# A change to a kernel

A Trainium2 kernel in Tile for eight cores. Each change is traced through the code before it is run; then its result is given, and at the end why.

## The inputs

From the reference program:

~~~python
kernel_name = 'mk_macaron_d1_jaxref_r4_ffece8'
~~~

The reference program's inputs, by name, type and shape, before any split over the cores:

~~~text
L0_attn_x: bfloat16 [1, 4096, 256]
L0_attn_w_in_local: bfloat16 [768, 256]
L0_attn_b_in_local: bfloat16 [768]
L0_attn_w_out_local: bfloat16 [256, 256]
L0_attn_b_out_local: bfloat16 [256]
L0_attn_w_in_global: bfloat16 [768, 256]
L0_attn_b_in_global: bfloat16 [768]
L0_attn_w_out_global: bfloat16 [256, 256]
L0_attn_b_out_global: bfloat16 [256]
L0_ffn_gate_weight: bfloat16 [32, 256]
L0_ffn_e_score_correction_bias: bfloat16 [32]
L0_ffn_experts_gate_up: bfloat16 [32, 256, 256]
L0_ffn_experts_down: bfloat16 [32, 256, 128]
L0_ffn_shared_gate_w: bfloat16 [256, 256]
L0_ffn_shared_up_w: bfloat16 [256, 256]
L0_ffn_shared_down_w: bfloat16 [256, 256]
~~~

## The kernel

This version passes the check below.

~~~python
from concourse import mybir, library_config
import concourse.bass as bass
from concourse.masks import make_identity
BF = mybir.dt.bfloat16
F16 = mybir.dt.float16
F32 = mybir.dt.float32
ALU = mybir.AluOpType
ACTF = mybir.ActivationFunctionType
AXX = mybir.AxisListType.X
PE = mybir.EngineType.PE
POOL = mybir.EngineType.Pool
ACTE = mybir.EngineType.Activation
DVE = mybir.EngineType.DVE
AX = ("core_a", "core_b", "hbm")
GROUP = [list(range(8))]
NEG = -3.0e38
BIG = 1.0e30
NP = 17
def input_shard_spec():
    return {"L0_attn_x": (None, AX, None)}
class K:
    pass
class Norm:
    def __init__(self, k, x):
        self.k, self.x = k, x
        self.hi = k.wk.tile([128, 2, 256], F16, name="ln_hi", tag="ln_hi", bufs=3)
        self.st = k.wk.tile([128, 2, 6], F32, name="ln_st", bufs=3)
        self.mv = k.wk.tile([128, 2, 2], F32, name="ln_mv", bufs=3)
        self.rs = k.wk.tile([128, 2, 2], F32, name="ln_rs", bufs=3)
    def stat(self, t):
        self.k.nc.vector.bn_stats(self.st[:, t, :], self.x[:, t, :])
    def scale(self, lo=0, hi=2):
        nc, mv = self.k.nc, self.mv
        for t in range(lo, hi):
            nc.vector.bn_aggr(mv[:, t, :], self.st[:, t, :])
        nc.vector.tensor_scalar(mv[:, lo:hi, 1:2], mv[:, lo:hi, 1:2], 1e-5, None, ALU.add)
        nc.gpsimd.tensor_tensor(self.rs[:, lo:hi, 0:1], mv[:, lo:hi, 1:2], self.k.mhalf[:, lo:hi].unsqueeze(2), ALU.pow)
    def apply(self, t):
        self.k.nc.vector.tensor_scalar(self.hi[:, t, :], self.x[:, t, :], self.mv[:, t, 0:1], self.rs[:, t, 0:1],
                                       ALU.subtract, ALU.mult)
    def apply_act(self, t):
        self.k.nc.scalar.activation(self.hi[:, t, :], self.x[:, t, :], ACTF.Identity, bias=self.rs[:, t, 1:2], scale=self.rs[:, t, 0:1])
    def neg(self):
        self.k.nc.vector.scalar_tensor_tensor(self.rs[:, :, 1:2], self.mv[:, :, 0:1], -1.0, self.rs[:, :, 0:1], ALU.mult, ALU.mult)
    def shift(self, apply=False):
        if apply:
            for t in range(2):
                self.apply_act(t)
                yield
        self.full = []
        for t in range(2):
            f = self.k.wk.tile([128, 256], F32, name="ln_full", bufs=4)
            self.k.nc.scalar.activation(f[:], self.x[:, t, :], ACTF.Identity, bias=self.rs[:, t, 1:2], scale=self.rs[:, t, 0:1])
            self.full.append(f)
            yield
    def wide(self):
        self.full = []
        for t in range(2):
            f = self.k.wk.tile([128, 256], F32, name="ln_full", bufs=4)
            self.k.nc.vector.tensor_scalar(f[:], self.x[:, t, :], self.mv[:, t, 0:1], self.rs[:, t, 0:1], ALU.subtract, ALU.mult)
            self.full.append(f)
    def low(self):
        self.lo = self.k.wk.tile([128, 2, 256], F16, name="ln_lo", bufs=2)
        for t in range(2):
            self.k.nc.vector.tensor_sub(self.lo[:, t, :], self.full[t][:], self.hi[:, t, :])
            yield
    def gen(self, stats=True):
        if stats:
            for t in range(2):
                self.stat(t)
                yield
        self.scale()
        yield
        yield
        for t in range(2):
            self.apply(t)
            yield
    def run(self):
        for _ in self.gen():
            pass
        return self.hi
def drain(g):
    for _ in g:
        pass
def to_T(k, src, name, bufs=2, act=False, tag="a"):
    nc = k.nc
    dst = k.wk.tile([128, 2, 256], F16, name=name, bufs=bufs)
    ps = k.ps.tile([128, 2, 256], F16, name="ps_t", tag=tag, bufs=3)
    for t in range(2):
        for c in range(2):
            nc.tensor.transpose(ps[:, c, t * 128:(t + 1) * 128], src[:, t, c * 128:(c + 1) * 128], k.ident[:])
    (nc.scalar.copy if act else nc.vector.tensor_copy)(dst[:], ps[:])
    return dst
def router(k, hiT, lo, name):
    nc, wk = k.nc, k.wk
    v = nc.vector
    loT = to_T(k, lo, "loT", act=True)
    yield
    lg = k.ps.tile([128, 2, 32], F32, name="ps_lg", tag="a", bufs=3)
    for t in range(2):
        n = 0
        for src in (hiT, loT):
            for c in range(2):
                nc.tensor.matmul(lg[:, t, :], src[:, c, t * 128:(t + 1) * 128], k.gw[:, c, :], start=(n == 0), stop=(n == 3))
                n += 1
    th = wk.tile([128, 2, 32], F32, name="r_th", bufs=2)
    nc.scalar.activation(th[:], lg[:], ACTF.Tanh, scale=0.5)
    s = wk.tile([128, 2, 32], F32, name="r_s", bufs=2)
    nc.scalar.activation(s[:], th[:], ACTF.Copy, bias=0.5, scale=0.5)
    yield
    f = wk.tile([128, 2, 32], F32, name="r_f", bufs=2)
    v.scalar_tensor_tensor(f[:], th[:], 0.5, k.rb[:], ALU.mult, ALU.add)
    yield
    f4 = f[:].rearrange("p t (g j) -> p t g j", j=4)
    gm = wk.tile([128, 2, 8], F32, name="r_gm", bufs=2)
    v.tensor_reduce(gm[:], f4, AXX, ALU.max)
    yield
    g8 = wk.tile([128, 2, 8], F32, name="r_g8", bufs=2)
    for t in range(2):
        v.max(g8[:, t, :], gm[:, t, :])
    yield
    v.memset(g8[:, :, 4:8], NEG)
    yield
    g2 = wk.tile([128, 2, 8], F32, name="r_g2", bufs=2)
    for t in range(2):
        v.match_replace(g2[:, t, :], g8[:, t, :], gm[:, t, :], BIG)
    yield
    fm = wk.tile([128, 2, 32], F32, name="r_fm", bufs=2)
    v.scalar_tensor_tensor(fm[:].rearrange("p t (g j) -> p t g j", j=4), g2[:].unsqueeze(3).to_broadcast([128, 2, 8, 4]),
                           0.1 * BIG, f4, ALU.is_ge, ALU.mult)
    yield
    t8 = wk.tile([128, 2, 8], F32, name="r_t8", bufs=2)
    for t in range(2):
        v.max(t8[:, t, :], fm[:, t, :])
    yield
    v.memset(t8[:, :, 6:8], NEG)
    yield
    f2 = wk.tile([128, 2, 32], F32, name="r_f2", bufs=2)
    for t in range(2):
        v.match_replace(f2[:, t, :], t8[:, t, :], fm[:, t, :], BIG)
    yield
    tw = wk.tile([128, 2, 32], F32, name="r_tw", bufs=2)
    v.scalar_tensor_tensor(tw[:], f2[:], 0.1 * BIG, s[:], ALU.is_ge, ALU.mult)
    yield
    sm = wk.tile([128, 2], F32, name="r_sm", bufs=2)
    v.tensor_reduce(sm[:], tw[:], AXX, ALU.add)
    yield
    v.tensor_scalar(sm[:], sm[:], 1e-20, None, ALU.add)
    yield
    v.reciprocal(sm[:], sm[:])
    yield
    c = wk.tile([128, 2, 32], F16, name="r_c", bufs=2)
    v.scalar_tensor_tensor(c[:], tw[:], 2.5, sm[:].unsqueeze(2).to_broadcast([128, 2, 32]), ALU.mult, ALU.mult)
    k.c[name] = c
def weights_row(k, c, name):
    nc, wk = k.nc, k.wk
    ps = k.ps.tile([32, 256], F16, name="ps_c", tag="a", bufs=3)
    for t in range(2):
        nc.tensor.transpose(ps[:, t * 128:(t + 1) * 128], c[:, t, :], k.ident[:])
    cT = wk.tile([32, 256], F16, name="r_cT", bufs=2)
    nc.vector.tensor_copy(cT[:], ps[:])
    row = wk.tile([1, 32 * 256], F16, name="r_row", bufs=1)
    k.rowq.dma_start(out=row[:].rearrange("o (e t) -> o e t", e=32), in_=cT[:])
    k.row[name] = row
def spread(k, name, lo, hi):
    cb = k.cb.setdefault(name, [])
    for n in range(lo, hi):
        t = k.wk.tile([128, 4, 256], F16, name="f_cb", bufs=10)
        k.nc.gpsimd.partition_broadcast(t[:], k.row[name][0:1, n * 1024:(n + 1) * 1024])
        cb.append(t)
def tick(k, n, jobs=None):
    jobs = k.jobs if jobs is None else jobs
    while jobs and n:
        try:
            next(jobs[0])
            n -= 1
        except StopIteration:
            jobs.pop(0)
class Half:
    def __init__(self, k, name):
        self.k, self.name, self.m = k, name, {}
        self.y = None
    def gu(self, p, hiT, ahead):
        k = self.k
        nc = k.nc
        g = k.ps.tile([128, 2, 256], F32, name="ps_g", tag="g", bufs=3)
        u = k.ps.tile([128, 2, 256], F32, name="ps_u", tag="g", bufs=3)
        for o, r in ((g, 0), (u, 1)):
            for i in range(2):
                for c in range(2):
                    if p == 0:
                        w = (k.sg if r == 0 else k.su)[:, c, i * 128:(i + 1) * 128]
                    else:
                        b = (2 * p - 2 + i) * 256 + r * 128
                        w = k.gT[:, c, b:b + 128]
                    nc.tensor.matmul(o[:, i, :], w, hiT[:, c, :], start=(c == 0), stop=(c == 1))
        ahead()
        sg = k.wk.tile([128, 2, 256], F16, name="f_sg", bufs=3)
        nc.scalar.activation(sg[:], g[:], ACTF.Silu)
        tick(k, 1, k.ajobs)
        m = k.wk.tile([128, 2, 256], F16, name="f_m", bufs=22)
        nc.vector.tensor_tensor(m[:], u[:], sg[:], ALU.mult)
        tick(k, 3)
        self.m[p] = m
    def scale(self, p):
        k = self.k
        if p == 0:
            return self.m[p]
        h = self.m[p]
        e = 2 * p - 2
        k.nc.vector.tensor_tensor(h[:], h[:], k.cb[self.name][e // 4][:, e % 4:e % 4 + 2, :], ALU.mult)
        tick(k, 1)
        return h
    def down(self, ps):
        k = self.k
        if self.y is None:
            self.y = [k.ps.tile([128, 256], F32, name=f"ps_y{t}", tag="yo"[t], bufs=1) for t in range(2)]
        hs = {p: self.m[p] for p in ps}
        for t in range(2):
            for p in ps:
                for i in range(2):
                    w = k.sd[:, i, :] if p == 0 else k.dT[:, (2 * p - 2 + i) * 256:(2 * p - 1 + i) * 256]
                    k.nc.tensor.matmul(self.y[t][:], hs[p][:, i, t * 128:(t + 1) * 128], w,
                                       start=(p == 0 and i == 0), stop=(p == NP - 1 and i == 1))
    def residual(self, x, dt, name, ts=(0, 1)):
        if ts[0] == 0:
            self.r = self.k.sb.tile([128, 2, 256], dt, name=name)
        r = self.r
        for t in ts:
            self.k.nc.vector.scalar_tensor_tensor(r[:, t, :], self.y[t][:], 0.5, x[:, t, :], ALU.mult, ALU.add)
        return r
def moe(k, hiT, events, names):
    H = [Half(k, names[0]), Half(k, names[1])]
    end = 2 * NP - 1
    plan = {8: [0]}
    nxt = 1
    for n in range(13, end):
        cap = nxt + 2 if nxt < NP else min(n - 1, NP + 3 * (n - 20) // 4, end - 7)
        plan[n] = []
        while nxt < (min(cap, NP) if nxt < NP else cap):
            plan[n].append(nxt)
            nxt += 1
    plan[end] = list(range(nxt, end + 1))
    order = list(range(2 * NP))
    for n in range(2 * NP):
        def ahead():
            must = max(plan.get(n + 1, []) + plan.get(n, []) + [-1])
            c = 0
            while order and order[0] < n and (order[0] <= must or (n > 21 and c < 1)):
                q = order.pop(0)
                H[q // NP].scale(q % NP)
                c += 1
        H[n // NP].gu(n % NP, hiT[n // NP], ahead)
        if n == 2 * NP - 1:
            H[1].scale(NP - 1)
        for ev in events.get(n, ()):
            ev(H)
        for h in range(2):
            ps = [q % NP for q in plan.get(n, []) if q // NP == h]
            if ps:
                H[h].down(ps)
            if NP - 1 in ps and h == 0:
                for ev in events["A"]:
                    ev(H)
    return H
class Local:
    def __init__(self, k, xT, tag):
        self.k, self.xT, self.tag = k, xT, tag
        self.qk, self.d, self.PT, self.S, self.mx = ([None] * 4 for _ in range(5))
    def bank(self, shape, dt, name, tag="a"):
        return self.k.ps.tile(shape, dt, name=name, tag=tag, bufs=3)
    def proj(self, ms, dve=(), tag="a"):
        k, nc = self.k, self.k.nc
        for m in ms:
            p = self.bank([128, 256], F32, "ps_qk", tag)
            for c in range(2):
                nc.tensor.matmul(p[:], k.wil[:, c, m * 128:(m + 1) * 128], self.xT[:, c, :], start=(c == 0), stop=(c == 1))
            o = k.wk.tile([128, 256], F16, name=f"a_qk{m}", bufs=2)
            if m in dve:
                nc.vector.tensor_scalar(o[:], p[:], k.bl[:, m:m + 1], None, ALU.add)
            else:
                nc.scalar.activation(o[:], p[:], ACTF.Identity, bias=k.bl[:, m:m + 1])
            self.qk[m] = o
    def values(self):
        k, nc = self.k, self.k.nc
        p = self.bank([128, 2, 256], F32, "ps_v")
        for t in range(2):
            for c in range(2):
                nc.tensor.matmul(p[:, t, :], self.xT[:, c, t * 128:(t + 1) * 128], k.wil[:, c, 512:768], start=(c == 0), stop=(c == 1))
        self.v = k.wk.tile([128, 2, 256], F16, name="a_v", bufs=2)
        nc.scalar.copy(self.v[:], p[:])
    def scores(self, r, now=True):
        k, nc = self.k, self.k.nc
        S = self.bank([128, 4, 64], F32, "ps_S")
        for t in range(2):
            for j in range(2):
                for i in range(2):
                    tok = slice(t * 128 + 64 * i, t * 128 + 64 * i + 64)
                    nc.tensor.matmul(S[64 * i:64 * i + 64, 2 * t + j, :], self.qk[j][32 * r:32 * r + 32, tok],
                                     self.qk[2 + j][32 * r:32 * r + 32, tok], start=True, stop=True, skip_group_check=True)
        self.S[r] = S
        if now:
            self.top(r)
            self.diff(r)
    def top(self, r):
        k, nc = self.k, self.k.nc
        self.mx[r] = k.wk.tile([128, 4], F32, name="a_mx", bufs=4)
        nc.vector.tensor_reduce(self.mx[r][:], self.S[r][:], AXX, ALU.max)
    def diff(self, r):
        k, nc = self.k, self.k.nc
        S, mx = self.S[r], self.mx[r]
        d = k.wk.tile([128, 4, 64], F32, name="a_d", bufs=6)
        nc.vector.tensor_tensor(d[:], S[:], mx[:].unsqueeze(2).to_broadcast([128, 4, 64]), ALU.subtract)
        self.d[r] = d
    def probs(self, r):
        k, nc = self.k, self.k.nc
        e = k.wk.tile([128, 4, 64], F16, name="a_e", bufs=4)
        nc.scalar.activation(e[:], self.d[r][:], ACTF.Exp, scale=32 ** -0.5)
        self.d[r] = e
    def flip(self, r):
        k, nc = self.k, self.k.nc
        pt = self.bank([128, 4, 64], F16, "ps_PT")
        for n in range(4):
            for i in range(2):
                sl = slice(64 * i, 64 * i + 64)
                nc.tensor.transpose(pt[sl, n, :], self.d[r][sl, n, :], k.ident[sl, sl])
        o = k.wk.tile([128, 4, 64], F16, name="a_PT", bufs=8)
        nc.scalar.copy(o[:], pt[:])
        self.PT[r] = o
    def mix(self, i):
        k, nc = self.k, self.k.nc
        if i == 0:
            self.aoT = k.wk.tile([128, 2, 2, 2, 64], F16, name="a_oT", bufs=2)
        if True:
            sl = slice(64 * i, 64 * i + 64)
            b = self.bank([128, 2, 4, 64], F32, "ps_av")
            for r in range(4):
                ro = slice(32 * r, 32 * r + 32)
                nc.tensor.matmul(b[ro, 1, :, :], k.ones[sl, :], self.PT[r][sl, :, :], start=True, stop=True, skip_group_check=True)
            for r in range(4):
                ro = slice(32 * r, 32 * r + 32)
                for t in range(2):
                    for j in range(2):
                        a = 4 * j + r
                        nc.tensor.matmul(b[ro, 0, 2 * t + j, :], self.v[sl, t, a * 32:a * 32 + 32], self.PT[r][sl, 2 * t + j, :],
                                         start=True, stop=True, skip_group_check=True)
            rc = k.wk.tile([128, 4, 64], F32, name="a_rc", bufs=2)
            nc.vector.reciprocal(rc[:], b[:, 1, :, :])
            nc.vector.tensor_tensor(self.aoT[:, :, :, i, :].rearrange("p j t q -> p t j q"),
                                    b[:, 0, :, :].rearrange("p (t j) q -> p t j q", j=2),
                                    rc[:].rearrange("p (t j) q -> p t j q", j=2), ALU.mult)
    def out(self):
        k, nc = self.k, self.k.nc
        self.o = k.ps.tile([128, 2, 256], F32, name="ps_o", tag=self.tag, bufs=1)
        for t in range(2):
            for j in range(2):
                nc.tensor.matmul(self.o[:, t, :], self.aoT[:, j, t, :, :].rearrange("p i q -> p (i q)"), k.wol[:, j, :],
                                 start=(t == 0 and j == 0), stop=False, skip_group_check=True)
    def finish(self, half, g, x1, name, norm):
        k, nc = self.k, self.k.nc
        for t in range(2):
            tt = 2 * half + t
            nc.tensor.matmul(self.o[:, t, :], k.ind2[:, tt * 128:(tt + 1) * 128], g[:], start=False, stop=True, skip_group_check=True)
        for t in range(2):
            nc.vector.tensor_add(norm.x[:, t, :], self.o[:, t, :], x1[:, t, :])
        for t in range(2):
            norm.stat(t)
def segment_means(k, hi, half):
    nc = k.nc
    p = k.ps.tile([128, 2, 2, 2], F32, name="ps_gm", tag="a", bufs=3)
    for t in range(2):
        for c in range(2):
            nc.tensor.matmul(p[:, c, t, :], hi[:, t, c * 128:(c + 1) * 128], k.ind[:], start=True, stop=True, skip_group_check=True)
    nc.vector.tensor_copy(k.mine[:].rearrange("p (c s) -> p c s", c=2)[:, :, 4 * half:4 * half + 4],
                          p[:].rearrange("p c t s -> p c (t s)"))
def global_attention(k):
    nc, sb, wk = k.nc, k.sb, k.wk
    def bank(shape, dt, name):
        return k.ps.tile(shape, dt, name=name, tag="g", bufs=3)
    m2 = k.mine[:].rearrange("p (c s) -> p c s", c=2)
    mT = sb.tile([128, 2, 64], F16, name="g_mT")
    nc.vector.tensor_copy(mT[:].rearrange("p c (r s) -> p c r s", r=8), k.every[:].rearrange("p r (c s) -> p c r s", c=2))
    pk = bank([128, 2, 72], F32, "ps_gk")
    for m in range(2):
        for c in range(2):
            nc.tensor.matmul(pk[:, m, 0:8], k.wig[:, c, m * 128:(m + 1) * 128], m2[:, c, :], start=(c == 0), stop=(c == 1))
    for m in range(2):
        for c in range(2):
            nc.tensor.matmul(pk[:, m, 8:72], k.wig[:, c, 256 + m * 128:256 + (m + 1) * 128], mT[:, c, :], start=(c == 0), stop=(c == 1))
    yield
    for m in range(2):
        nc.vector.tensor_scalar(k.gq[:, m, 0:8], pk[:, m, 0:8], k.bg[:, m:m + 1], 0.125, ALU.add, ALU.mult)
    kk = sb.tile([128, 2, 64], F16, name="g_k")
    nc.vector.tensor_tensor(kk[:], pk[:, :, 8:72], k.bg[:, 2:4].unsqueeze(2).to_broadcast([128, 2, 64]), ALU.add)
    S = bank([128, 64], F32, "ps_gS")
    for a in range(4):
        m, sl = a // 2, slice(64 * (a % 2), 64 * (a % 2) + 64)
        nc.tensor.matmul(S[32 * a:32 * a + 32, :], k.gq[sl, m, :], kk[sl, m, :], start=True, stop=True, skip_group_check=True)
    yield
    mx = wk.tile([128, 1], F32, name="g_mx")
    nc.vector.tensor_reduce(mx[:], S[:], AXX, ALU.max, negate=True)
    pv = bank([64, 256], F32, "ps_gv")
    for c in range(2):
        nc.tensor.matmul(pv[:], mT[:, c, :], k.wig[:, c, 512:768], start=(c == 0), stop=(c == 1))
    e = wk.tile([128, 64], F32, name="g_e")
    sm = wk.tile([128, 1], F32, name="g_sm")
    nc.scalar.activation(e[:], S[:], ACTF.Exp, bias=mx[:], accum_out=sm[:])
    yield
    rc = wk.tile([128, 1], F32, name="g_rc")
    nc.vector.reciprocal(rc[:], sm[:])
    e2 = wk.tile([128, 64], F16, name="g_e2")
    nc.vector.tensor_scalar(e2[:], e[:], rc[:], None, ALU.mult)
    pp = bank([64, 128], F16, "ps_gP")
    nc.tensor.transpose(pp[:], e2[:], k.ident[:])
    v = sb.tile([64, 256], F16, name="g_v")
    nc.scalar.copy(v[:], pv[:])
    yield
    PT = wk.tile([64, 128], F16, name="g_PT")
    nc.vector.tensor_copy(PT[:], pp[:])
    po = bank([128, 2, 8], F32, "ps_go")
    for a in range(4):
        nc.tensor.matmul(po[64 * (a % 2):64 * (a % 2) + 64, a // 2, :], v[:, a * 64:a * 64 + 64], PT[:, 32 * a:32 * a + 8],
                         start=True, stop=True, skip_group_check=True)
    yield
    o = wk.tile([128, 2, 8], F16, name="g_o")
    nc.vector.tensor_copy(o[:], po[:])
    pg = bank([8, 256], F32, "ps_gg")
    for m in range(2):
        nc.tensor.matmul(pg[:], o[:, m, :], k.wog[:, m, :], start=(m == 0), stop=(m == 1))
    yield
    g = wk.tile([8, 256], F16, name="g_g")
    nc.vector.tensor_add(g[:], pg[:], k.bo[:])
    k.g = g
def kernel(tc, ins, outs):
    nc = tc.nc
    k = K()
    k.nc, k.tc = nc, tc
    k.row, k.cb, k.c = {}, {}, {}
    k.jobs, k.ajobs = [], []
    out = outs[0]
    I = {n[3:]: a for n, a in ins.items()}
    with tc.sbuf_pool(name="cst", bufs=1) as cst, tc.sbuf_pool(name="sb", bufs=1) as k.sb, \
            tc.sbuf_pool(name="wk", bufs=1) as k.wk, tc.psum_pool(name="ps", bufs=1) as k.ps, \
            tc.manual_schedule(engines={PE, POOL, ACTE, DVE}):
        x0 = []
        for h in range(2):
            t = cst.tile([128, 2, 256], BF, name=f"x0{h}")
            (nc.sync, nc.scalar)[h].dma_start(out=t[:], in_=I["attn_x"][0, h * 256:(h + 1) * 256, :].rearrange("(t p) h -> p t h", p=128))
            x0.append(t)
        nc.scalar.preload_act_table_set("silu_and_others")
        k.ident = cst.tile([128, 128], F16, name="ident")
        make_identity(nc, k.ident[:])
        k.mhalf = cst.tile([128, 2], F32, name="mhalf")
        nc.gpsimd.memset(k.mhalf[:], -0.5)
        rbb = cst.tile([128, 32], BF, name="rbb")
        nc.scalar.dma_start(out=rbb[:], in_=I["ffn_e_score_correction_bias"][:].partition_broadcast(128))
        def wT(name, ap, rows, cols):
            t = cst.tile([128, cols // 128, rows], BF, name=name)
            nc.sync.dma_start_transpose(out=t[:], in_=ap)
            return t
        k.sg = wT("sgw", I["ffn_shared_gate_w"][:], 256, 256)
        k.su = wT("suw", I["ffn_shared_up_w"][:], 256, 256)
        k.gw = wT("gw", I["ffn_gate_weight"][:], 32, 256)
        k.gT = cst.tile([128, 2, 32 * 256], BF, name="gT")
        k.dT = cst.tile([128, 32 * 256], BF, name="dT")
        gf = I["ffn_experts_gate_up"][:].rearrange("e r h -> (e r) h")
        df = I["ffn_experts_down"][:].rearrange("e h i -> (e h) i")
        def load(kind, e0, n):
            a, b = e0 * 256, (e0 + n) * 256
            if kind == "g":
                nc.sync.dma_start_transpose(out=k.gT[:, :, a:b], in_=gf[a:b, :])
            else:
                nc.sync.dma_start_transpose(out=k.dT[:, a:b].unsqueeze(1), in_=df[a:b, :])
        for e0, n in ((0, 2), (2, 2), (4, 4), (8, 4)):
            load("g", e0, n)
        k.sd = wT("sdw", I["ffn_shared_down_w"][:], 256, 256)
        load("g", 12, 4)
        load("g", 16, 4)
        load("d", 0, 8)
        load("g", 20, 4)
        load("d", 8, 8)
        load("g", 24, 4)
        load("g", 28, 4)
        load("d", 16, 8)
        load("d", 24, 8)
        k.wil = wT("wil", I["attn_w_in_local"][:], 768, 256)
        k.wol = wT("wol", I["attn_w_out_local"][:], 256, 256)
        k.wig = wT("wig", I["attn_w_in_global"][:], 768, 256)
        k.wog = wT("wog", I["attn_w_out_global"][:], 256, 256)
        k.gq = cst.tile([128, 2, 32], F16, name="g_q")
        k.ind2 = cst.tile([8, 512], F16, name="ind2")
        k.ind = cst.tile([128, 2], F16, name="ind")
        k.ones = cst.tile([128, 32], F16, name="ones")
        k.rb = cst.tile([128, 2, 32], F32, name="rb")
        k.mine = k.sb.tile([128, 16], F16, name="g_mine")
        k.every = k.sb.tile([128, 8, 16], F16, name="g_every")
        nc.gpsimd.memset(k.ind2[:], 1.0)
        nc.gpsimd.affine_select(out=k.ind2[:], in_=k.ind2[:], compare_op=ALU.is_ge, fill=0.0, base=0, pattern=[[1, 512]], channel_multiplier=-64)
        nc.gpsimd.affine_select(out=k.ind2[:], in_=k.ind2[:], compare_op=ALU.is_ge, fill=0.0, base=63, pattern=[[-1, 512]], channel_multiplier=64)
        N = {"a": Norm(k, x0[0]), "b": Norm(k, x0[1])}
        N["a"].run()
        hiT = [to_T(k, N["a"].hi, "hiT"), None]
        N["a"].neg()
        drain(N["a"].shift())
        N["b"].run()
        N["b"].neg()
        nc.gpsimd.load_library(library_config.all_libraries[10])
        nc.gpsimd.memset(k.gq[:], 0.0)
        nc.gpsimd.memset(k.ones[:], 1.0)
        nc.gpsimd.memset(k.ind[:], 0.0)
        for i in range(2):
            nc.gpsimd.memset(k.ind[64 * i:64 * i + 64, i:i + 1], 1.0 / 64)
        blb = cst.tile([128, 2, 6], BF, name="blb")
        for n, nm in enumerate(("attn_b_in_local", "attn_b_in_global")):
            nc.sync.dma_start(out=blb[:, n, :], in_=I[nm][:].rearrange("(m p) -> p m", p=128))
        bob = cst.tile([8, 2, 256], BF, name="bo2")
        nc.sync.dma_start(out=bob[:, 0, :], in_=I["attn_b_out_local"][:].partition_broadcast(8))
        nc.sync.dma_start(out=bob[:, 1, :], in_=I["attn_b_out_global"][:].partition_broadcast(8))
        def biases():
            blf = cst.tile([128, 2, 6], F32, name="blf")
            nc.vector.tensor_copy(blf[:], blb[:])
            k.bl, k.bg = blf[:, 0, :], blf[:, 1, :]
        def out_bias(H):
            k.bo = cst.tile([8, 256], F32, name="bo")
            vb = cst.tile([128, 2, 2, 8], BF, name="vb")
            nc.vector.tensor_copy(vb[:], blb[:, :, 4:6].unsqueeze(3).to_broadcast([128, 2, 2, 8]))
            p = k.ps.tile([8, 256], F32, name="ps_vb", tag="a", bufs=3)
            for n, w in enumerate((k.wol, k.wog)):
                for j in range(2):
                    nc.tensor.matmul(p[:], vb[:, n, j, :], w[:, j, :], start=(n == 0 and j == 0), stop=(n == 1 and j == 1))
            nc.vector.tensor_add(k.bo[:], bob[:, 0, :], bob[:, 1, :])
            nc.vector.tensor_add(k.bo[:], k.bo[:], p[:])
        ctx = {}
        def begin(h, name, nm):
            def f(H):
                while k.jobs:
                    tick(k, 1)
                r = router(k, ctx["hiT"][h], N[nm].lo, name)
                next(r)
                ctx[name] = r
            return f
        def logits(name):
            def f(H):
                next(ctx[name])
                k.jobs.append(ctx[name])
            return f
        def end(name, n=8):
            def f(H):
                while k.jobs:
                    tick(k, 1)
                weights_row(k, k.c[name], name)
                spread(k, name, 0, n)
            return f
        def bg(make):
            return lambda H: k.jobs.append(make())
        k.rowq = nc.gpsimd
        ctx["hiT"] = hiT
        drain(N["a"].low())
        def bshift(H):
            k.ajobs.append(N["b"].shift())
        def first(H):
            nc.vector.tensor_scalar(k.rb[:], rbb[:].unsqueeze(1).to_broadcast([128, 2, 32]), 0.5, None, ALU.add)
            begin(0, "1A", "a")(H)
        def TB(H):
            while k.ajobs:
                tick(k, 1, k.ajobs)
            hiT[1] = to_T(k, N["b"].hi, "hiT")
            k.jobs.append(N["b"].low())
        x1 = [None, None]
        xT = [None, None]
        loc = [None, None]
        def x1A(H):
            x1[0] = H[0].residual(x0[0], F32, "x1A")
            N["c"] = Norm(k, x1[0])
            k.jobs.append(N["c"].gen())
        def a1(H):
            while k.jobs:
                tick(k, 1)
            biases()
            xT[0] = to_T(k, N["c"].hi, "xT", act=True)
            segment_means(k, N["c"].hi, 0)
            loc[0] = Local(k, xT[0], "o")
        def P(*ms):
            return lambda H: loc[0].proj(ms)
        def S(r):
            return lambda H: loc[0].scores(r)
        def rest(H):
            spread(k, "1B", 4, 8)
        ev = {1: [first], 2: [logits("1A")], 3: [bshift], 8: [end("1A")], 9: [TB], 11: [begin(1, "1B", "b")], 12: [logits("1B")], 17: [end("1B", 4)], "A": [x1A],
              23: [a1, rest], 24: [P(0, 2)], 25: [P(1, 3)], 26: [lambda H: loc[0].values()], 27: [S(0)], 28: [S(1)], 29: [S(2)], 30: [S(3)], 31: [out_bias]}
        H = moe(k, hiT, ev, ("1A", "1B"))
        nc.scalar.preload_act_table_set("natural_log_exp_and_others")
        A = loc[0]
        for r in range(4):
            A.probs(r)
        for t in range(2):
            x1[1] = H[1].residual(x0[1], F32, "x1B", (t,))
            if t == 0:
                N["d"] = Norm(k, x1[1])
            N["d"].stat(t)
            N["d"].scale(t, t + 1)
        for r in range(4):
            A.flip(r)
        N["d"].apply(0)
        N["d"].apply(1)
        A.mix(0)
        segment_means(k, N["d"].hi, 1)
        with tc.collective(replica_groups=GROUP, shared_outs=[k.every[:]], sems=1) as cc:
            (recv,) = cc.sems
            cc.remote_dma_broadcast_einops(k.every[:], k.mine[:], remote_sem=recv, repeat="R p f -> S p R f")
            cc.wait_inc(recv, 16, acquire=[k.every[:]])
        xT[1] = to_T(k, N["d"].hi, "xT", act=True)
        A.mix(1)
        B = loc[1] = Local(k, xT[1], "y")
        B.proj([0, 2], (2,))
        B.proj([1, 3], (), "g")
        ga = global_attention(k)
        next(ga)
        next(ga)
        B.scores(0, False)
        A.out()
        next(ga)
        B.top(0)
        next(ga)
        B.diff(0)
        B.probs(0)
        B.scores(1, False)
        next(ga)
        B.top(1)
        B.scores(2, False)
        next(ga)
        B.diff(1)
        B.probs(1)
        x2 = [k.sb.tile([128, 2, 256], F32, name=f"x2{h}") for h in range(2)]
        N["e"], N["f"] = Norm(k, x2[0]), Norm(k, x2[1])
        drain(ga)
        B.top(2)
        A.finish(0, k.g, x1[0], "x2A", N["e"])
        B.values()
        B.scores(3, False)
        N["e"].scale()
        B.flip(0)
        B.flip(1)
        B.diff(2)
        B.probs(2)
        B.top(3)
        B.diff(3)
        B.probs(3)
        B.flip(2)
        N["e"].apply(0)
        N["e"].apply(1)
        N["e"].neg()
        hiT2 = [to_T(k, N["e"].hi, "hiT", tag="g"), None]
        B.flip(3)
        N["e"].wide()
        drain(N["e"].low())
        B.mix(0)
        B.mix(1)
        nc.scalar.preload_act_table_set("silu_and_others")
        k.rowq = nc.sync
        ctx["hiT"] = hiT2
        every = [k.sb.tile([128, 8, 2, 256], BF, name="every0")]
        final = [k.sb.tile([128, 8, 256], BF, name=f"final{t}") for t in range(2)]
        def store(h, t, src, engs):
            o = out[0].rearrange("(r x) h -> x r h", r=8)[h * 256 + t * 128:h * 256 + t * 128 + 128]
            w = 8 // len(engs)
            for n, e in enumerate(engs):
                e.dma_start(out=o[:, n * w:(n + 1) * w, :], in_=src[:, n * w:(n + 1) * w, :])
        def spread_rows(cc, sem, dst, src):
            cc.remote_dma_broadcast_einops(dst, src, remote_sem=sem, repeat="R p f -> S p R f")
        def x3A(H):
            x3 = H[0].residual(x2[0], BF, "x3A")
            with tc.collective(replica_groups=GROUP, shared_outs=[every[0][:]], sems=1) as cc:
                spread_rows(cc, cc.sems[0], every[0][:].rearrange("p r t h -> p r (t h)"), x3[:].rearrange("p t h -> p (t h)"))
                cc.wait_inc(cc.sems[0], 16, acquire=[every[0][:]])
            for t in range(2):
                store(0, t, every[0][:, :, t, :], [nc.sync])
        def last(Hb):
            with tc.collective(replica_groups=GROUP, shared_outs=[e[:] for e in final], sems=2) as cc:
                for t in range(2):
                    x3 = Hb.residual(x2[1], BF, "x3B", (t,))
                    spread_rows(cc, cc.sems[t], final[t][:], x3[:, t, :])
                for t in range(2):
                    cc.wait_inc(cc.sems[t], 16, acquire=[final[t][:]])
            for t in range(2):
                store(1, t, final[t][:], [nc.sync, nc.scalar])
        def rowsB(H):
            B.out()
            B.finish(1, k.g, x1[1], "x2B", N["f"])
            N["f"].scale()
        def TB2(H):
            while k.ajobs:
                tick(k, 1, k.ajobs)
            hiT2[1] = to_T(k, N["f"].hi, "hiT")
            k.jobs.append(N["f"].low())
        def fshift(H):
            N["f"].neg()
            k.ajobs.append(N["f"].shift(True))
        ev = {0: [begin(0, "2A", "e"), rowsB], 1: [logits("2A")], 2: [fshift], 7: [end("2A")], 8: [TB2],
              10: [begin(1, "2B", "f")], 11: [logits("2B")], 16: [end("2B")], "A": [x3A]}
        H = moe(k, hiT2, ev, ("2A", "2B"))
        last(H[1])
~~~

## The check

Each version is built for the chip and then run in the instruction-level simulator with its race detector on. The run must end, and the outputs must be finite and agree with the reference within bounds. A version can fail by a data race, a semaphore race, a deadlock, NaN or inf, wrong values, a read of memory that it has not written, or a refusal by the build. The simulator fills memory that was never written with NaN and refuses most reads of bytes that still belong to an earlier tile. Tile gives a tile its slot at its first write; tiles of one tag take their slots in the order in which the code first writes them, while other ready work may be reordered; a deadlock over slots is found when the kernel is built.

## Change 1, to the kernel above

~~~diff
--- before.py
+++ after.py
@@ -287,74 +287,64 @@
         for t in range(2):
             for c in range(2):
                 nc.tensor.matmul(p[:, t, :], self.xT[:, c, t * 128:(t + 1) * 128], k.wil[:, c, 512:768], start=(c == 0), stop=(c == 1))
-        self.v = k.wk.tile([128, 2, 256], F16, name="a_v", bufs=2)
-        nc.scalar.copy(self.v[:], p[:])
-    def scores(self, r, now=True):
-        k, nc = self.k, self.k.nc
-        S = self.bank([128, 4, 64], F32, "ps_S")
-        for t in range(2):
+        self.v = k.v1[self.tag]
+        nc.scalar.copy(self.v[:, :, :, 0:32], p[:].rearrange("p t (a d) -> p t a d", d=32))
+    def scores(self, q):
+        k, nc = self.k, self.k.nc
+        S = self.bank([128, 2, 4, 64], F32, "ps_S")
+        self.each(q, lambda z, i, n, a, b: nc.tensor.matmul(S[64 * i:64 * i + 64, z, n, :], a, b, start=True, stop=True, skip_group_check=True))
+        self.S[q] = S
+    def each(self, q, f):
+        for z in range(2):
+            ro = slice(64 * q + 32 * z, 64 * q + 32 * z + 32)
+            for t in range(2):
+                for j in range(2):
+                    for i in range(2):
+                        tok = slice(t * 128 + 64 * i, t * 128 + 64 * i + 64)
+                        f(z, i, 2 * t + j, self.qk[j][ro, tok], self.qk[2 + j][ro, tok])
+    def top(self, q):
+        k, nc = self.k, self.k.nc
+        self.mx[q] = k.wk.tile([128, 2, 4], BF, name="a_mx", bufs=4)
+        nc.vector.tensor_reduce(self.mx[q][:], self.S[q][:], AXX, ALU.max, negate=True)
+    def turned(self, q):
+        k, nc = self.k, self.k.nc
+        S = self.bank([128, 2, 4, 64], F32, "ps_ST")
+        mx = self.mx[q]
+        def f(z, i, n, a, b):
+            sl = slice(64 * i, 64 * i + 64)
+            nc.tensor.matmul(S[sl, z, n, :], b, a, start=True, stop=False, skip_group_check=True)
+            nc.tensor.matmul(S[sl, z, n, :], mx[sl, z, n:n + 1].to_broadcast([64, 64]), k.ident[sl, sl], start=False, stop=True, skip_group_check=True)
+        self.each(q, f)
+        self.S[q] = S
+    def probs(self, q):
+        k, nc = self.k, self.k.nc
+        e = k.wk.tile([128, 2, 4, 64], F16, name="a_PT", bufs=4)
+        nc.scalar.activation(e[:], self.S[q][:], ACTF.Exp, scale=32 ** -0.5)
+        self.PT[q] = e
+    def mix(self, t, norm=True):
+        k, nc = self.k, self.k.nc
+        if t == 0:
+            self.ao = k.wk.tile([128, 2, 256], F16, name="a_o", bufs=2)
+        b = self.bank([128, 8, 33], F32, "ps_av")
+        for r in range(4):
             for j in range(2):
+                a = 4 * j + r
                 for i in range(2):
-                    tok = slice(t * 128 + 64 * i, t * 128 + 64 * i + 64)
-                    nc.tensor.matmul(S[64 * i:64 * i + 64, 2 * t + j, :], self.qk[j][32 * r:32 * r + 32, tok],
-                                     self.qk[2 + j][32 * r:32 * r + 32, tok], start=True, stop=True, skip_group_check=True)
-        self.S[r] = S
-        if now:
-            self.top(r)
-            self.diff(r)
-    def top(self, r):
-        k, nc = self.k, self.k.nc
-        self.mx[r] = k.wk.tile([128, 4], F32, name="a_mx", bufs=4)
-        nc.vector.tensor_reduce(self.mx[r][:], self.S[r][:], AXX, ALU.max)
-    def diff(self, r):
-        k, nc = self.k, self.k.nc
-        S, mx = self.S[r], self.mx[r]
-        d = k.wk.tile([128, 4, 64], F32, name="a_d", bufs=6)
-        nc.vector.tensor_tensor(d[:], S[:], mx[:].unsqueeze(2).to_broadcast([128, 4, 64]), ALU.subtract)
-        self.d[r] = d
-    def probs(self, r):
-        k, nc = self.k, self.k.nc
-        e = k.wk.tile([128, 4, 64], F16, name="a_e", bufs=4)
-        nc.scalar.activation(e[:], self.d[r][:], ACTF.Exp, scale=32 ** -0.5)
-        self.d[r] = e
-    def flip(self, r):
-        k, nc = self.k, self.k.nc
-        pt = self.bank([128, 4, 64], F16, "ps_PT")
-        for n in range(4):
-            for i in range(2):
-                sl = slice(64 * i, 64 * i + 64)
-                nc.tensor.transpose(pt[sl, n, :], self.d[r][sl, n, :], k.ident[sl, sl])
-        o = k.wk.tile([128, 4, 64], F16, name="a_PT", bufs=8)
-        nc.scalar.copy(o[:], pt[:])
-        self.PT[r] = o
-    def mix(self, i):
-        k, nc = self.k, self.k.nc
-        if i == 0:
-            self.aoT = k.wk.tile([128, 2, 2, 2, 64], F16, name="a_oT", bufs=2)
-        if True:
-            sl = slice(64 * i, 64 * i + 64)
-            b = self.bank([128, 2, 4, 64], F32, "ps_av")
-            for r in range(4):
-                ro = slice(32 * r, 32 * r + 32)
-                nc.tensor.matmul(b[ro, 1, :, :], k.ones[sl, :], self.PT[r][sl, :, :], start=True, stop=True, skip_group_check=True)
-            for r in range(4):
-                ro = slice(32 * r, 32 * r + 32)
-                for t in range(2):
-                    for j in range(2):
-                        a = 4 * j + r
-                        nc.tensor.matmul(b[ro, 0, 2 * t + j, :], self.v[sl, t, a * 32:a * 32 + 32], self.PT[r][sl, 2 * t + j, :],
-                                         start=True, stop=True, skip_group_check=True)
-            rc = k.wk.tile([128, 4, 64], F32, name="a_rc", bufs=2)
-            nc.vector.reciprocal(rc[:], b[:, 1, :, :])
-            nc.vector.tensor_tensor(self.aoT[:, :, :, i, :].rearrange("p j t q -> p t j q"),
-                                    b[:, 0, :, :].rearrange("p (t j) q -> p t j q", j=2),
-                                    rc[:].rearrange("p (t j) q -> p t j q", j=2), ALU.mult)
+                    sl = slice(64 * i, 64 * i + 64)
+                    nc.tensor.matmul(b[sl, a, :], self.PT[r // 2][sl, r % 2, 2 * t + j, :], self.v[sl, t, a, :],
+                                     start=True, stop=True, skip_group_check=True)
+        rc = k.wk.tile([128, 8, 1], F32, name="a_rc", bufs=2)
+        nc.vector.reciprocal(rc[:], b[:, :, 32:33])
+        nc.vector.tensor_tensor(self.ao[:, t, :].rearrange("p (a d) -> p a d", d=32), b[:, :, 0:32],
+                                rc[:].to_broadcast([128, 8, 32]), ALU.mult)
+    def turn(self):
+        self.aoT = to_T(self.k, self.ao, "a_oT", act=True)
     def out(self):
         k, nc = self.k, self.k.nc
         self.o = k.ps.tile([128, 2, 256], F32, name="ps_o", tag=self.tag, bufs=1)
         for t in range(2):
             for j in range(2):
-                nc.tensor.matmul(self.o[:, t, :], self.aoT[:, j, t, :, :].rearrange("p i q -> p (i q)"), k.wol[:, j, :],
+                nc.tensor.matmul(self.o[:, t, :], self.aoT[:, j, t * 128:(t + 1) * 128], k.wol[:, j, :],
                                  start=(t == 0 and j == 0), stop=False, skip_group_check=True)
     def finish(self, half, g, x1, name, norm):
         k, nc = self.k, self.k.nc
@@ -488,9 +478,9 @@
         k.wig = wT("wig", I["attn_w_in_global"][:], 768, 256)
         k.wog = wT("wog", I["attn_w_out_global"][:], 256, 256)
         k.gq = cst.tile([128, 2, 32], F16, name="g_q")
+        k.v1 = {h: cst.tile([128, 2, 8, 33], F16, name=f"v1{h}") for h in "oy"}
         k.ind2 = cst.tile([8, 512], F16, name="ind2")
         k.ind = cst.tile([128, 2], F16, name="ind")
-        k.ones = cst.tile([128, 32], F16, name="ones")
         k.rb = cst.tile([128, 2, 32], F32, name="rb")
         k.mine = k.sb.tile([128, 16], F16, name="g_mine")
         k.every = k.sb.tile([128, 8, 16], F16, name="g_every")
@@ -506,7 +496,8 @@
         N["b"].neg()
         nc.gpsimd.load_library(library_config.all_libraries[10])
         nc.gpsimd.memset(k.gq[:], 0.0)
-        nc.gpsimd.memset(k.ones[:], 1.0)
+        for h in "oy":
+            nc.gpsimd.memset(k.v1[h][:, :, :, 32:33], 1.0)
         nc.gpsimd.memset(k.ind[:], 0.0)
         for i in range(2):
             nc.gpsimd.memset(k.ind[64 * i:64 * i + 64, i:i + 1], 1.0 / 64)
@@ -583,79 +574,70 @@
         def P(*ms):
             return lambda H: loc[0].proj(ms)
         def S(r):
-            return lambda H: loc[0].scores(r)
+            def f(H):
+                loc[0].scores(r)
+                loc[0].top(r)
+            return f
         def rest(H):
             spread(k, "1B", 4, 8)
         ev = {1: [first], 2: [logits("1A")], 3: [bshift], 8: [end("1A")], 9: [TB], 11: [begin(1, "1B", "b")], 12: [logits("1B")], 17: [end("1B", 4)], "A": [x1A],
-              23: [a1, rest], 24: [P(0, 2)], 25: [P(1, 3)], 26: [lambda H: loc[0].values()], 27: [S(0)], 28: [S(1)], 29: [S(2)], 30: [S(3)], 31: [out_bias]}
+              23: [a1, rest], 24: [P(0, 2)], 25: [P(1, 3)], 26: [lambda H: loc[0].values()], 28: [S(0)], 30: [S(1)], 31: [out_bias]}
         H = moe(k, hiT, ev, ("1A", "1B"))
         nc.scalar.preload_act_table_set("natural_log_exp_and_others")
         A = loc[0]
-        for r in range(4):
-            A.probs(r)
+        for q in range(2):
+            A.turned(q)
+            A.probs(q)
         for t in range(2):
             x1[1] = H[1].residual(x0[1], F32, "x1B", (t,))
             if t == 0:
                 N["d"] = Norm(k, x1[1])
             N["d"].stat(t)
             N["d"].scale(t, t + 1)
-        for r in range(4):
-            A.flip(r)
         N["d"].apply(0)
         N["d"].apply(1)
-        A.mix(0)
         segment_means(k, N["d"].hi, 1)
         with tc.collective(replica_groups=GROUP, shared_outs=[k.every[:]], sems=1) as cc:
             (recv,) = cc.sems
             cc.remote_dma_broadcast_einops(k.every[:], k.mine[:], remote_sem=recv, repeat="R p f -> S p R f")
             cc.wait_inc(recv, 16, acquire=[k.every[:]])
         xT[1] = to_T(k, N["d"].hi, "xT", act=True)
-        A.mix(1)
+        A.mix(0)
         B = loc[1] = Local(k, xT[1], "y")
         B.proj([0, 2], (2,))
         B.proj([1, 3], (), "g")
+        A.mix(1)
+        B.scores(0)
         ga = global_attention(k)
         next(ga)
+        B.top(0)
+        B.values()
         next(ga)
-        B.scores(0, False)
+        B.scores(1)
+        next(ga)
+        B.turned(0)
+        B.probs(0)
+        B.top(1)
+        A.turn()
+        next(ga)
         A.out()
         next(ga)
-        B.top(0)
         next(ga)
-        B.diff(0)
-        B.probs(0)
-        B.scores(1, False)
-        next(ga)
-        B.top(1)
-        B.scores(2, False)
-        next(ga)
-        B.diff(1)
+        B.turned(1)
         B.probs(1)
         x2 = [k.sb.tile([128, 2, 256], F32, name=f"x2{h}") for h in range(2)]
         N["e"], N["f"] = Norm(k, x2[0]), Norm(k, x2[1])
         drain(ga)
-        B.top(2)
         A.finish(0, k.g, x1[0], "x2A", N["e"])
-        B.values()
-        B.scores(3, False)
+        B.mix(0)
         N["e"].scale()
-        B.flip(0)
-        B.flip(1)
-        B.diff(2)
-        B.probs(2)
-        B.top(3)
-        B.diff(3)
-        B.probs(3)
-        B.flip(2)
+        B.mix(1)
         N["e"].apply(0)
         N["e"].apply(1)
         N["e"].neg()
         hiT2 = [to_T(k, N["e"].hi, "hiT", tag="g"), None]
-        B.flip(3)
         N["e"].wide()
         drain(N["e"].low())
-        B.mix(0)
-        B.mix(1)
         nc.scalar.preload_act_table_set("silu_and_others")
         k.rowq = nc.sync
         ctx["hiT"] = hiT2
@@ -685,6 +667,7 @@
             for t in range(2):
                 store(1, t, final[t][:], [nc.sync, nc.scalar])
         def rowsB(H):
+            B.turn()
             B.out()
             B.finish(1, k.g, x1[1], "x2B", N["f"])
             N["f"].scale()
~~~

### Trace

1. The hunks, in order.
 - `values`: the target becomes `k.v1[self.tag]`, a `[128,2,8,33]` F16 constant tile, columns 0:32 only.
 - `scores(q)`: a `[128,2,4,64]` F32 tile on tag "a" (2048 bytes, one whole bank) holds heads' rows `64q+32z` for z=0,1.
 - `top`: a negated maximum into BF `a_mx`.
 - `turned`: key-by-query scores plus an accumulated matmul adding minus max.
 - `probs`: Exp from PSUM into `a_PT`, bufs=4.
 - `mix(t)`: 33-column outputs and a division into `a_o`; `turn` uses `to_T`, and `out` slices its result.
 - Constants: `v1` with ones in column 32; `k.ones` is removed.
 - Event table and main sequence: S at 28 and 30, new placement of `turned`, `mix`, `turn`, and `B.turn()` in `rowsB`.

2. `values`. `p[:].rearrange("p t (a d) -> p t a d", d=32)` is [128,2,8,32], equal to `self.v[:, :, :, 0:32]`. Is column 32 written? `nc.gpsimd.memset(k.v1[h][:, :, :, 32:33], 1.0)` runs for "o" and "y", and the two Locals carry exactly those tags. All 33 columns are written before the first `mix`. `k.ones` had its only reader in the old `mix`. Closed.

3. Indices of the scores. Row slice `64q+32z` with q=r//2, z=r%2 is 32r, as in the old code. `S[64i:64i+64, z, n, :]` with n=2t+j covers 2·4·64 = 512 fp32 columns on both halves, so `top` reads only written data. The reduce gives [128,2,4], the shape of `a_mx`. It is a maximum, not a sum, so a BF output only rounds it. Whether the builder objects to a BF output here is not printed; no accumulation is involved.

4. `turned`, as arithmetic. `matmul(S, b, a)` gives out[key, query]. The second matmul has stationary `mx[sl,z,n:n+1].to_broadcast([64,64])`, moving `k.ident[sl, sl]`: out[m, n'] = mx[n'], minus the maximum of query n' on every key row. BF with F16 operands already occurs between `k.sg` and `hiT`. The rounding error of the maximum is common to a query's numerator and denominator, so it cancels in `mix`. Arithmetic closes.

5. `has_written` in `turned`. Each pair is start=True, then start=False on the same columns. The next pair's start clears the bits of its bank and quadrants, but earlier pairs there have had their addition issued. By program order alone no partial sum is lost. That order is tested in step 8.

6. `mix`. Stationary `PT[r//2][sl, r%2, 2t+j, :]` is [64 keys, 64 queries], moving `v[sl,t,a,:]` is [64,33]; out `b[sl,a,:]` holds the value sum and, in column 32, the denominator. Eight groups of 33 fp32 take 1056 bytes, one bank. Row tiles 0 and 64 write here, but i=0 only partitions 0-63 and i=1 only 64-127: different quadrants. `ao[:, t, a*32+d]` puts token 128t+64i+q at partition 64i+q; `to_T` gives chunk c=j, since a=4j+r. `out` slices it with the same layout. Closed.

7. Slots and cycles. Up to B.turned1, the tag "a" order after the first MoE is turned0, turned1, segment_means, xT, A.mix0, proj0, proj2, A.mix1, B.scores0, values, B.scores1, B.turned0, A.turn, B.turned1. With three slots, B.turned0 needs one of them free: B.scores0 can be gone, since `B.top(0)` precedes it. A.turn needs another slot free: values can be gone, since its ACT copy precedes. B.turned1 needs another slot free: B.scores1 can be gone, since `B.top(1)` precedes. `a_PT` takes four tiles in four slots, `a_mx` four in four. The generator still yields six times, and six `next` calls precede `drain(ga)`. In `rowsB`, `B.turn()` comes before `B.out()`. SBUF shrinks: `a_d` (6 KiB), `a_e` and half the `a_PT` count go, against about 4 KiB for `v1` and `a_o`. No cycle is found.

8. PE writers of one bank. Can two matmuls that use different rows of the array be in flight into the same bank and quadrant? In the old `scores(r)` every matmul of a tile used rows 32r: one row tile per bank. In the new `scores(0)`, the loop of z=0 ends with
 - z=0, n=3, i=0: rows 0-31, output partitions 0-63;
 - z=0, n=3, i=1: rows 0-31, output partitions 64-127;

 then z=1 begins with n=0, i=0: rows 32-63, output partitions 0-63, columns 256 onward of the same bank. The tile shape is still 32 rows by 64 columns, so the tiling mode is the same. For q=1 the rows are 64-95 and 96-127. The Trainium skill's PSUM page says different row tiles cannot access one bank at the same time, that software must synchronise them, and that two TensorE writes from different row tiles of one mode into one bank and quadrant raise the collision error.

9. Does anything order them? Both are on PE, and Tile gives two TensorE instructions queue order only, stated to be sufficient except across row tiles; the advice there, for writes into one bank, is to give each row tile its own PSUM tile. Here z=0 and z=1 share the tile `ps_S`. The Trainium skill's TensorE page describes matmuls in distinct row groups starting about 4 ns apart and overlapping, though completing in program order. Completion order does not separate their writes in time. No engine wait stands between the two z trips: `each` emits only matmuls. The suspicion does not close.

10. `turned` sharpens it. For q=0, i=1 the first matmul uses rows 0-31 into partitions 64-127, and its addition uses `mx[64:128]`, rows 64-127, into the very same bytes. The rows are disjoint, so the row-tile exception concerns an accumulate on bytes just written. For q=1, i=0 the same holds mirrored. The two tile sizes differ (32 and 64 rows), and the measured statement covers one tiling mode, so this pair is less certain than step 8.

11. Does the passing code hold the same pattern? Old `flip` used rows `sl` into partitions `sl`: disjoint quadrants. Old `mix` had one `sl` per bank. The global scores write separate 32-partition strips. `finish` adds a K=8 matmul after K=128 ones, where the full-array matmul covers the same rows. None has disjoint row tiles of one mode in one bank and quadrant, so the pattern is new.

12. Weighing. Values, layouts, slots, space and first writes close. What stays open is the shared bank of `scores` and `turned`: first met at event 28, `loc[0].scores(0)`, at the change of z, and again in `turned`. It would show as a PSUM bank conflict between unordered PE writes, provided the detector models row tiles. If it takes queue order as sufficient, the arithmetic is right and the version passes. The forecast is a data race in PSUM.

Verdict before the run: it fails with a data race (chance of passing: 38 in 100).

### Result

The version failed with a data race.

~~~text
concourse.bass_interp.WorkerRaceCondition: Worker process crashed during simulation: 1 (exit code 1), 2 (exit code 1), 3 (exit code 1), 4 (exit code 1), 5 (exit code 1), 6 (exit code 1), 7 (exit code 1), 8 (exit code 1)
Worker 1 raised bass_rust.PsumBankConflict: PSUM bank conflict (core 0): PE WRITE(ps_S_951) and the earlier PE WRITE(ps_S_951) both use PSUM bank 0, partitions 0-31, and nothing orders them: the earlier instruction is PE instruction #766 and engine PE is only synchronized with PE instructions through #720. PSUM collision: two Tensor Engine matmuls from different row tiles (stationary operands at SBUF partitions 0 and 32, tiling mode 32x64) write the same PSUM bank quadrant (partitions 0-63 and 0-63) without ordering. The PE array runs different row tiles of one tiling mode concurrently; on trn [cut]
Prior Instruction I-958 :  PE Matmult out=[dt.float32@ps_S_951_set+192:[[512, 64], [1, 64]]] in=[dt.float16@a_qk3_890_set+128:[[256, 32], [1, 64]], dt.float16@a_qk1_885_set+128:[[256, 32], [1, 64]]] start_tensor_calc=True stop_tensor_calc=True tile_size=(32, 64) tile_position=(0, 0) ldweights=False  layer=timed_kernel
Current Instruction I-960 :  PE Matmult out=[dt.float32@ps_S_951_set+256:[[512, 64], [1, 64]]] in=[dt.float16@a_qk2_861_set+8192:[[256, 32], [1, 64]], dt.float16@a_qk0_856_set+8192:[[256, 32], [1, 64]]] start_tensor_calc=True stop_tensor_calc=True tile_size=(32, 64) tile_position=(32, 0) ldweights=False  layer=timed_kernel
Prior Instruction Traceback:
File "kernel.py", line 585, in kernel
H = moe(k, hiT, ev, ("1A", "1B"))
File "kernel.py", line 257, in moe
ev(H)
File "kernel.py", line 578, in f
loc[0].scores(r)
File "kernel.py", line 295, in scores
self.each(q, lambda z
~~~

## Trying a fix

Steps 8 and 9 found this fault: I-958 (rows 0) and I-960 (rows 32), mode 32x64, write `ps_S_951`, bank 0, partitions 0-63, unordered. Each `z` needs its own bank, in `turned` too; step 10's disjoint-row addition becomes full-height. `B.top(1)` must free slots before `B.turned(0)`.

~~~diff
--- before.py
+++ after.py
@@ -292,6 +292,6 @@
     def scores(self, q):
         k, nc = self.k, self.k.nc
-        S = self.bank([128, 2, 4, 64], F32, "ps_S")
-        self.each(q, lambda z, i, n, a, b: nc.tensor.matmul(S[64 * i:64 * i + 64, z, n, :], a, b, start=True, stop=True, skip_group_check=True))
+        S = [self.bank([128, 4, 64], F32, "ps_S") for z in range(2)]
+        self.each(q, lambda z, i, n, a, b: nc.tensor.matmul(S[z][64 * i:64 * i + 64, n, :], a, b, start=True, stop=True, skip_group_check=True))
         self.S[q] = S
     def each(self, q, f):
@@ -306,13 +306,14 @@
         k, nc = self.k, self.k.nc
         self.mx[q] = k.wk.tile([128, 2, 4], BF, name="a_mx", bufs=4)
-        nc.vector.tensor_reduce(self.mx[q][:], self.S[q][:], AXX, ALU.max, negate=True)
+        for z in range(2):
+            nc.vector.tensor_reduce(self.mx[q][:, z, :], self.S[q][z][:], AXX, ALU.max, negate=True)
     def turned(self, q):
         k, nc = self.k, self.k.nc
-        S = self.bank([128, 2, 4, 64], F32, "ps_ST")
+        S = [self.bank([128, 4, 64], F32, "ps_ST") for z in range(2)]
         mx = self.mx[q]
         def f(z, i, n, a, b):
             sl = slice(64 * i, 64 * i + 64)
-            nc.tensor.matmul(S[sl, z, n, :], b, a, start=True, stop=False, skip_group_check=True)
-            nc.tensor.matmul(S[sl, z, n, :], mx[sl, z, n:n + 1].to_broadcast([64, 64]), k.ident[sl, sl], start=False, stop=True, skip_group_check=True)
+            nc.tensor.matmul(S[z][sl, n, :], b, a, start=True, stop=False, skip_group_check=True)
+            nc.tensor.matmul(S[z][sl, n, :], mx[:, z, n:n + 1].to_broadcast([128, 64]), k.ident[:, sl], start=False, stop=True, skip_group_check=True)
         self.each(q, f)
         self.S[q] = S
@@ -320,5 +321,6 @@
         k, nc = self.k, self.k.nc
         e = k.wk.tile([128, 2, 4, 64], F16, name="a_PT", bufs=4)
-        nc.scalar.activation(e[:], self.S[q][:], ACTF.Exp, scale=32 ** -0.5)
+        for z in range(2):
+            nc.scalar.activation(e[:, z, :, :], self.S[q][z][:], ACTF.Exp, scale=32 ** -0.5)
         self.PT[q] = e
     def mix(self, t, norm=True):
@@ -616,7 +618,7 @@
         B.scores(1)
         next(ga)
+        B.top(1)
         B.turned(0)
         B.probs(0)
-        B.top(1)
         A.turn()
         next(ga)
~~~

Every score bank now has one 32-row tile; the 128-row addition selects the same maxima through `k.ident[:, sl]`. Tag "a" still has three slots: the two turned tiles of B reuse those of `values` and the first `scores(1)` tile, both read earlier in code. PSUM space stays the same. Open risks are the 128-by-64 matmul at output partition 64, its mixing with the 32-row mode in one bank, and later races that the first hid. Chance of passing: 82 in 100.

The patched version passed the check.

The pass bears out one score bank per 32-row tile; the patched version was not run on a chip. It cures the fault, giving up the reduction and the activation that covered both values of `z`, which are four heads. The 128-row addition was not tested alone. "`B.top(1)` must free slots" is not shown: that DVE read needs nothing from `turned(0)`, so the old order closes no cycle. "the two turned tiles of B" holds for `turned(0)`; B has four.

## Why change 1 failed

The deciding rule comes from the Trainium skill's PSUM page: two row tiles of one tiling mode may not write one bank quadrant unless software orders them, and queue order does not. Before the change each r had its own `[128, 4, 64]` tile, padded to one bank, which kept every writer there in one row tile. The hazard is real on trn2: the page gives error 1004 for such writes from 4 fp32 columns per matmul; these write 64.

The trace in hindsight. The forecast of change 1 was right. Steps 8 and 9 decided it, down to the crossing from z=0, n=3 to z=1, n=0 and the 32 by 64 tile.

Step 7 is false in its space account: "half the `a_PT` count go" frees nothing, since 8·512 and 4·1024 are both 4096 bytes. The conclusion stands, as `a_d`, `a_e` and `a_v` go.

The result settles step 12's doubt whether the detector models row tiles, and step 3's about the build accepting the BF maximum.

Step 10's pair of two tile sizes was not reached by the failing run. The patched version replaces its 64-row addition by one over all 128 rows: `k.ident[:, sl]` is zero outside the rows of `sl`, so the same maximum is added, and no addition uses rows disjoint from those of its scores. Each addition still directly follows its own scores, so a later start clears no bit that it needs.

To carry over. When a change merges several heads' small-K matmuls into one PSUM tile, compare the stationary start partitions of all writers per bank and quadrant. Different row tiles of one tiling mode need separate banks, separate quadrants or real synchronisation, since PE queue order does not separate their writes.
